# Reordering the key blocks in the score and attention matmuls, and moving the "scores finished" waits to another semaphore

A Trainium2 kernel in raw Bass, reviewed for correctness before it was run.

## The reference

~~~python
import numpy as np
import jax
import jax.numpy as jnp
def _softmax(x, axis=-1):
    return jax.nn.softmax(x, axis=axis)
def _gelu(x):
    return jax.nn.gelu(x, approximate=True)
def _silu(x):
    return jax.nn.silu(x)
def _sigmoid(x):
    return jax.nn.sigmoid(x)
def _layernorm(x, axis=-1, eps=1e-05):
    m = jnp.mean(x, axis=axis, keepdims=True)
    v = jnp.var(x, axis=axis, keepdims=True)
    return (x - m) / jnp.sqrt(v + eps)
def _scatter_add(tgt, idx, src, axis=0):
    return tgt.at[idx].add(src)
def _segment_sum(src, seg, n):
    return jax.ops.segment_sum(src, seg, n)
kernel_name = 'mk_prb_d1_jaxref_r8_c0c512'
def setup_inputs(seed: int=0):
    np.random.seed(seed)
    _w = jnp.asarray
    def _L0_attn_setup():
        import jax, jax.numpy as jnp
        import numpy as np
        BATCH, SEQ, HIDDEN = (2, 512, 512)
        HEADS, HEAD_DIM, BLOCK = (32, 128, 32)
        LAYER_IDX, N_LAYERS = (1, 32)
        EPS = 1e-05
        def _decays():
            base = 1.0 / 2.0 ** (8.0 / HEADS)
            exponent = jnp.arange(HEADS, dtype=jnp.float32) + 1.0
            factor = 1.0 - LAYER_IDX / (N_LAYERS - 1 + 1e-05) + 1e-05
            slope = (base ** exponent * factor)[:, None, None]
            r = jnp.arange(BLOCK, dtype=jnp.float32) + 1.0
            q_decay = jnp.exp(-slope * r[:, None])
            k_decay = jnp.exp(-slope * (BLOCK - r)[:, None])
            diff = r[:, None] - r[None, :]
            diag = slope[None] * diff[None, None]
            diag = jnp.where(diag >= 0, -diag, -jnp.inf)
            diag_decay = jnp.exp(diag)
            block_decay = jnp.exp(-slope * BLOCK)
            return (q_decay, k_decay, diag_decay, block_decay)
        key = jax.random.key(seed)
        ks = jax.random.split(key, 5)
        s = 0.02
        return {'hidden_states': jax.random.normal(ks[0], (BATCH, SEQ, HIDDEN), jnp.float32), 'qkv_w': jax.random.normal(ks[1], (3 * HEADS * HEAD_DIM, HIDDEN), jnp.float32) * s, 'out_w': jax.random.normal(ks[2], (HIDDEN, HEADS * HEAD_DIM), jnp.float32) * s, 'gate_w': jax.random.normal(ks[3], (HEADS * HEAD_DIM, HIDDEN), jnp.float32) * s, 'norm_w': jnp.ones((HEADS * HEAD_DIM,), jnp.float32)}
    _L0_attn_in = _L0_attn_setup()
    def _L0_ffn_setup():
        import jax, jax.numpy as jnp
        import numpy as np
        R = 16
        NUM_EXPERTS = 8
        TOP_K = 2
        LORA_ALPHA = 32
        SCALING = LORA_ALPHA / R
        key = jax.random.key(seed)
        ks = jax.random.split(key, 6)
        d_in, d_out = (512, 512)
        x = jax.random.normal(ks[0], (4, 256, d_in), dtype=jnp.float32)
        W_base = jax.random.normal(ks[1], (d_out, d_in), dtype=jnp.float32) * 0.02
        b_base = jax.random.normal(ks[2], (d_out,), dtype=jnp.float32) * 0.02
        W_router = jax.random.normal(ks[3], (NUM_EXPERTS, d_in), dtype=jnp.float32) * 0.01
        A = jax.random.normal(ks[4], (NUM_EXPERTS, R, d_in), dtype=jnp.float32) * 0.02
        B = jax.random.normal(ks[5], (NUM_EXPERTS, d_out, R), dtype=jnp.float32) * 0.02
        return {'x': x, 'W_base': W_base, 'b_base': b_base, 'W_router': W_router, 'A': A, 'B': B}
    _L0_ffn_in = _L0_ffn_setup()
    _d = {'L0_attn_hidden_states': _L0_attn_in['hidden_states'], 'L0_attn_qkv_w': _L0_attn_in['qkv_w'], 'L0_attn_out_w': _L0_attn_in['out_w'], 'L0_attn_gate_w': _L0_attn_in['gate_w'], 'L0_attn_norm_w': _L0_attn_in['norm_w'], 'L0_ffn_W_base': _L0_ffn_in['W_base'], 'L0_ffn_b_base': _L0_ffn_in['b_base'], 'L0_ffn_W_router': _L0_ffn_in['W_router'], 'L0_ffn_A': _L0_ffn_in['A'], 'L0_ffn_B': _L0_ffn_in['B']}
    _x0 = _d['L0_attn_hidden_states']
    _d['L0_attn_hidden_states'] = jax.random.normal(jax.random.fold_in(jax.random.key(seed), 1), (2, 512, 512), dtype=_x0.dtype)
    del _x0
    return _d
def reference(L0_attn_hidden_states, L0_attn_qkv_w, L0_attn_out_w, L0_attn_gate_w, L0_attn_norm_w, L0_ffn_W_base, L0_ffn_b_base, L0_ffn_W_router, L0_ffn_A, L0_ffn_B):
    def _L0_attn_ref(hidden_states, qkv_w, out_w, gate_w, norm_w):
        import jax, jax.numpy as jnp
        import numpy as np
        BATCH, SEQ, HIDDEN = (2, 512, 512)
        HEADS, HEAD_DIM, BLOCK = (32, 128, 32)
        LAYER_IDX, N_LAYERS = (1, 32)
        EPS = 1e-05
        def _decays():
            base = 1.0 / 2.0 ** (8.0 / HEADS)
            exponent = jnp.arange(HEADS, dtype=jnp.float32) + 1.0
            factor = 1.0 - LAYER_IDX / (N_LAYERS - 1 + 1e-05) + 1e-05
            slope = (base ** exponent * factor)[:, None, None]
            r = jnp.arange(BLOCK, dtype=jnp.float32) + 1.0
            q_decay = jnp.exp(-slope * r[:, None])
            k_decay = jnp.exp(-slope * (BLOCK - r)[:, None])
            diff = r[:, None] - r[None, :]
            diag = slope[None] * diff[None, None]
            diag = jnp.where(diag >= 0, -diag, -jnp.inf)
            diag_decay = jnp.exp(diag)
            block_decay = jnp.exp(-slope * BLOCK)
            return (q_decay, k_decay, diag_decay, block_decay)
        b, s, _ = hidden_states.shape
        h, d, bs = (HEADS, HEAD_DIM, BLOCK)
        nb = s // bs
        q_decay, k_decay, diag_decay, block_decay = _decays()
        qkv = jax.nn.silu(hidden_states @ qkv_w.T)
        qkv = qkv.reshape(b, s, h, 3, d)
        q = jnp.moveaxis(qkv[:, :, :, 0], 2, 1)
        k = jnp.moveaxis(qkv[:, :, :, 1], 2, 1)
        v = jnp.moveaxis(qkv[:, :, :, 2], 2, 1)
        def to_blocks(x):
            return jnp.moveaxis(x.reshape(b, h, nb, bs, d), 2, 0)
        qb, kb, vb = (to_blocks(q), to_blocks(k), to_blocks(v))
        def step(kv, blk):
            cq, ck, cv = blk
            scores = jnp.einsum('bhnd,bhmd->bhnm', cq, ck) * diag_decay
            intra = jnp.einsum('bhnm,bhmd->bhnd', scores, cv)
            inter = jnp.einsum('bhnd,bhde->bhne', cq * q_decay, kv)
            kv_next = kv * block_decay + jnp.einsum('bhnd,bhne->bhde', ck * k_decay, cv)
            return (kv_next, intra + inter)
        kv0 = jnp.zeros((b, h, d, d), hidden_states.dtype)
        _, out_blocks = jax.lax.scan(step, kv0, (qb, kb, vb))
        attn = jnp.moveaxis(out_blocks, 0, 2)
        attn = attn.reshape(b, h, s, d).transpose(0, 2, 1, 3).reshape(b, s, h * d)
        xf = attn.astype(jnp.float32)
        xf = xf * jax.lax.rsqrt(jnp.mean(xf * xf, axis=-1, keepdims=True) + EPS)
        normed = norm_w * xf.astype(attn.dtype)
        gate = jax.nn.sigmoid(hidden_states @ gate_w.T)
        return gate * normed @ out_w.T
    def _L0_ffn_ref(x, W_base, b_base, W_router, A, B):
        import jax, jax.numpy as jnp
        import numpy as np
        R = 16
        NUM_EXPERTS = 8
        TOP_K = 2
        LORA_ALPHA = 32
        SCALING = LORA_ALPHA / R
        orig_shape = x.shape
        d_in = x.shape[-1]
        x_flat = x.reshape(-1, d_in)
        logits = x_flat @ W_router.T
        probs = jax.nn.softmax(logits, axis=-1)
        topk_probs, topk_idx = jax.lax.top_k(probs, TOP_K)
        topk_probs = topk_probs / jnp.sum(topk_probs, axis=-1, keepdims=True)
        onehot = jax.nn.one_hot(topk_idx, NUM_EXPERTS, dtype=x.dtype)
        combine = jnp.einsum('nk,nke->ne', topk_probs, onehot)
        h = jnp.einsum('nd,erd->ner', x_flat, A)
        hw = h * combine[:, :, None]
        expert_out = jnp.einsum('ner,eor->no', hw, B) * SCALING
        base_out = x_flat @ W_base.T + b_base
        out = base_out + expert_out
        return out.reshape(*orig_shape[:-1], W_base.shape[0])
    x = L0_attn_hidden_states
    xn = _layernorm(x, axis=-1)
    x = x + _L0_attn_ref(xn, L0_attn_qkv_w, L0_attn_out_w, L0_attn_gate_w, L0_attn_norm_w) + _L0_ffn_ref(xn, L0_ffn_W_base, L0_ffn_b_base, L0_ffn_W_router, L0_ffn_A, L0_ffn_B)
    return x
_drawn_inputs = setup_inputs
def setup_inputs(seed=0):
    import zlib
    import numpy as np
    out = dict(_drawn_inputs(seed))
    spreads = {'L0_attn_norm_w': (1.0, 0.2)}
    factors = {'L0_ffn_b_base': 3.786}
    for name, (base, spread) in spreads.items():
        noise = np.random.default_rng([zlib.crc32(name.encode()), seed]).standard_normal(out[name].shape)
        drawn = base * np.exp(spread * noise) if base else spread * noise
        out[name] = jnp.asarray(drawn.astype(out[name].dtype))
    for name, factor in factors.items():
        out[name] = (out[name] * factor).astype(out[name].dtype)
    return out
~~~

## The kernel before

This version passed the check below.

Parts that the change does not touch are left out, as marked.

~~~python
from contextlib import ExitStack
import concourse.bass as bass
from concourse import mybir
F32 = mybir.dt.float32
F32R = mybir.dt.float32r
ALU = mybir.AluOpType
ACT = mybir.ActivationFunctionType
AX = mybir.AxisListType
P = 128
BATCH, SEQ, HID = 2, 512, 512
HEADS, D = 32, 128
KC = HID // P
TB = SEQ // P
NTB = BATCH * TB
GH = 2
GROUPS = HEADS // GH
EXPERTS, RANK, TOP_K = 8, 16, 2
ER = EXPERTS * RANK
LORA_SCALING = 32 / RANK
EPS = 1e-5
CONSTS = 5
SGS = HEADS // 4
STEPS = 8
UNITS = 8
V1, V2, QK1, QK2, G23, QK3, QK0, G01 = range(UNITS)
LAST = -UNITS
NEXT = UNITS
EV = {LAST + QK0: -1, V1: 0, V2: 1, QK1: 2, QK2: 3, QK3: 4, QK0: 5}
HEAD_OF = {LAST + QK0: 0, QK1: 1, QK2: 2, QK3: 3, QK0: 4}
UNIT_OF_HEAD = (LAST + QK0, QK1, QK2, QK3)
PRODUCT = {1: (0, 0), 2: (1, 1), 3: (6, 2), 4: (2, 6), 5: (3, 3), 6: (4, 4), 7: (5, 5)}
PIECE_OF = {1: 1, 2: 3, 3: 4, 4: 3, 5: 2, 6: 2, 7: 2}
BANK_OF = {1: "p", 2: "p", 3: "r", 4: "q", 5: "r", 6: "q", 7: "q"}
ROW = {"p": 0, "r": 0, "q": 1, "x": 1}
COL = {"p": 0, "r": 1, "q": 0, "x": 1}
BANK_AT = {(0, 0): "p", (0, 1): "r", (1, 0): "q", (1, 1): "x"}
P_LEN = tuple(SEQ - P * j for j in range(TB))
P_AT = tuple(sum(P_LEN[:j]) for j in range(TB))
P_COLS = P_AT[TB - 1]
S_ORDER = (0, 1, 3, 2)
K_COLS = (TB - 1) * P
G_AT = (0, 1, 2, 0, 2, 1, 0, 2)
G_FREE = (-4, 0, 0, 4, 4, 8, 8, 12)
SLOPES = tuple(2.0 ** (-8.0 / HEADS * (h + 1)) * (1.0 - 1 / (32 - 1 + 1e-5) + 1e-5) for h in range(HEADS))
def at_least(eng, sem, value):
    if isinstance(value, int) and value <= 0:
        return
    eng.wait_ge(sem, value)
def unit(g, i):
    return UNITS * g + i
def ev(g, i):
    return 6 * g + EV[i]
def raw_full(g, k):
    return 32 * (5 * g + (k // 2 + 2))
def weights_in(g, i):
    return raw_full(g, RAW_OF[i])
RAW_OF = {V1: 0, V2: 1, QK1: 2, QK2: 3, G23: 5, QK3: 6, QK0: 7, G01: 9, NEXT + V1: 10, NEXT + V2: 11}
RAW_WO = (4, 8)
FFN_W = (160, 162, 163, 161)
FFN_B = 164
def build(nc, x, w_chunks, norm_w, a_router, b_base, slopes, out):
    x_tok = x.rearrange("b (t p) c -> p (b t) c", p=P)
    out_tok = out.rearrange("b (t p) c -> p (b t) c", p=P)
    near_dram = nc.dram_tensor("near_dram", (HEADS, P, 2 * P), F32, kind="Internal").ap()
    hw_dram = nc.dram_tensor("hw_dram", (P, NTB * P), F32, kind="Internal").ap()
    ctx = ExitStack()
    with ctx:
        def sb(name, shape, dt=F32, at=ctx):
            return at.enter_context(nc.sbuf_tensor(name, shape, dt))
        def bank(name, n=1):
            return ctx.enter_context(nc.psum_tensor(name, [P, n, 512], F32))
        def sem(name):
            return ctx.enter_context(nc.semaphore(name))
        b_hi = sb("b_hi", [P, 3, 2, SEQ], F32R)
        b_lo = sb("b_lo", [P, 3, 2, SEQ], F32R)
        with ExitStack() as early:
            near = [sb(f"near{i}", [P, HEADS // 2, 2 * P], at=early) for i in range(2)]
        c_hi = sb("c_hi", [P, 4, 2, SEQ], F32R)
        c_lo = sb("c_lo", [P, 4, 2, SEQ], F32R)
# ... lines 80 to 102 left out
        for b in range(BATCH):
            with ExitStack() as within:
                q_hi[b] = sb(f"q_hi{b}", [P, SEQ], F32R, within)
                q_lo[b] = sb(f"q_lo{b}", [P, SEQ], F32R, within)
                k_hi[b] = sb(f"k_hi{b}", [P, K_COLS], F32R, within)
                k_lo[b] = sb(f"k_lo{b}", [P, K_COLS], F32R, within)
                q_last[b] = sb(f"q_end{b}", [P, P], at=within)
                k_last[b] = sb(f"k_end{b}", [P, P], at=within)
# ... lines 111 to 123 left out
        with ExitStack() as within:
            v_hi, v_lo, v_last = ({} for _ in range(3))
            for r in range(2):
                for b in range(BATCH):
                    v_hi[r, b] = sb(f"v_hi{r}{b}", [P, TB - 1, 256], F32R, within)
                    v_lo[r, b] = sb(f"v_lo{r}{b}", [P, TB - 1, 256], F32R, within)
                    v_last[r, b] = sb(f"v_end{r}{b}", [P, 256], at=within)
            p_hi = sb("p_hi", [P, P_COLS], F32R, within)
            p_lo = sb("p_lo", [P, P_COLS], F32R, within)
            p_last = sb("p_end", [P, P], at=within)
            g_hi = [sb(f"g_hi{i}", [P, SEQ], F32R, within) for i in range(3)]
            g_lo = [sb(f"g_lo{i}", [P, SEQ], F32R, within) for i in range(3)]
# ... lines 136 to 152 left out
        score23 = bank("score23")[:, 0, :]
        att = bank("att")[:, 0, :]
        outp = bank("outp")[:, 0, :]
        turn = [score[:, 0, :], score[:, 1, :], att, outp]
        routed = [score[:, 0, :], score[:, 1, :], att]
        first_bank = [bp, bq, br, score23]
        x_in = [sem(f"x_in{t}") for t in range(NTB)]
# ... lines 160 to 183 left out
        tab_made = sem("tab_made")
        s01, s23, mask01, mask23 = sem("s01"), sem("s23"), sem("mask01"), sem("mask23")
        phi01_done, phi2_done, plo01_done, plo2_done = sem("phi01_done"), sem("phi2_done"), sem("plo01_done"), sem("plo2_done")
        att_ready, squared, summed, gated_done = sem("att_ready"), sem("squared"), sem("summed"), sem("gated_done")
        ghi_done, glo_done, out_ready, acc_done = sem("ghi_done"), sem("glo_done"), sem("out_ready"), sem("acc_done")
        hwhi_done, hwlo_done, bthi_done, btlo_done = sem("hwhi_done"), sem("hwlo_done"), sem("bthi_done"), sem("btlo_done")
# ... lines 190 to 202 left out
        def _(sp):
# ... lines 204 to 212 left out
            def load_near(head):
                at_least(sp, mask01, 4 * head)
                at_least(sp, mask23, 4 * head)
                sp.dma_start(table[:, 0:2 * P], near_dram[bass.ds(head, 1)].rearrange("a p n -> (a p) n")).then_inc(near_in, 16)
            def unit_taken(g, i):
# ... lines 218 to 232 left out
            load_near(0)
            def body(g, first=False, final=False):
                unit_taken(g, V1)
                load_rows(0, 20 * g + 5, 20 * g + 6)
# ... lines 237 to 242 left out
                load_rows(1, 20 * g + 13, 20 * g + 17)
                if first:
                    sp.wait_ge(hwt_done, 2)
                    sp.dma_start(hw_dram, hw_t).then_inc(hw_out, 16)
                sp.wait_ge(wolo, 2 * g + 1)
                load_rows(0, 20 * g + 15, 20 * g + 16)
                unit_taken(g, G23)
                if final:
                    load_base(1, FFN_W[0], FFN_W[2])
                else:
                    load_rows(1, 20 * g + 20, 20 * g + 22)
                load_near(4 * g + 2)
                unit_taken(g, QK3)
                if final:
                    sp.wait_ge(hw_out, 16)
                    sp.dma_start(raw[0][:, :, :].rearrange("p a n -> p (a n)"), hw_dram).then_inc(raw_in[0], 16)
                    sp.wait_ge(hwlo_done, 1)
                    sp.dma_start(raw[0][:, 0:2, :], w_chunks[FFN_B:FFN_B + 1].rearrange("a p (c n) -> (a p) c n", c=2)).then_inc(raw_in[0], 16)
                    sp.wait_ge(btlo_done, 1)
                load_rows(0, 20 * g + 18, 20 * g + 19)
                unit_taken(g, QK0)
                if final:
                    load_base(1, FFN_W[1], FFN_W[3])
                else:
                    load_rows(1, 20 * g + 23, 20 * g + 27)
                load_near(4 * g + 3)
                if not final:
                    sp.wait_ge(wolo, 2 * g + 2)
                    load_v(0, 0, 20 * g + 21, 20 * g + 31, 3)
                    unit_taken(g, G01)
                    load_v(1, 1, 20 * g + 21, 20 * g + 31, 3)
                    load_near(4 * g + 4)
            body(0, first=True)
            with sp.Fori(1, SGS - 1) as g:
                body(g)
            body(SGS - 1, final=True)
            sp.wait_ge(att_ready, STEPS * (SGS - 1) + 4)
            sp.dma_start(base_b[:], b_base.rearrange("(a h) -> a h", a=1).to_broadcast([P, HID])).then_inc(bias_in, 16)
            for b in range(BATCH):
                sp.wait_ge(s23, 2 * STEPS * SGS - 2 + 2 * b)
                for t in range(TB):
                    sp.dma_start(y[b][:, t, :], x_tok[:, b * TB + t, :]).then_inc(y_in[b][t // 2], 16)
            for t in (0, 1, 4, 5, 2, 3, 6, 7):
                if t < TB:
                    sp.wait_ge(result_done, t + 1)
                else:
                    sp.wait_ge(last_done, t - TB + 1)
                sp.dma_start(out_tok[:, t, :], acc[:, t, :]).then_inc(stored, 16)
            sp.wait_ge(stored, 16 * NTB)
        @block.gpsimd
        def _(pool):
            pool.iota(diff[:], pattern=[[-1, 2 * P]], base=0, channel_multiplier=1,
                      allow_small_or_imprecise_dtypes=True).then_inc(diff_made, 1)
            pool.wait_ge(diff_made, 1)
            pool.affine_select(out=diff[:], in_=diff[:], compare_op=ALU.is_ge, fill=-1e6, base=0,
                               pattern=[[1, 2 * P]], channel_multiplier=-1).then_inc(diff_made, 1)
            pool.memset(ident[:], 0.0).then_inc(consts, 1)
            pool.wait_ge(consts, 1)
            pool.affine_select(out=ident[:], in_=ident[:], compare_op=ALU.not_equal, fill=1.0, base=0,
                               pattern=[[-1, P]], channel_multiplier=1).then_inc(consts, 1)
            pool.memset(minus_half[:], -0.5).then_inc(consts, 1)
            pool.memset(ones[:], 1.0).then_inc(consts, 1)
            pool.memset(sum_sq[:], 0.0).then_inc(consts, 1)
            pool.wait_ge(consts, CONSTS)
            def power(n, cols):
                pool.wait_ge(pow_ready, n)
                pool.tensor_tensor(rs[:, 1, cols], rs[:, 0, cols], minus_half[:, cols], ALU.pow).then_inc(pow_done, 1)
            def weights(g):
                def combine(i):
                    n = unit(g, i)
                    r = raw[RAW_OF[i] % 2]
                    pool.wait_ge(raw_in[RAW_OF[i] % 2], weights_in(g, i))
                    for j in (2, 4):
                        at_least(pool, whi[j], n)
                        at_least(pool, wlo[j], n)
                    pool.tensor_tensor(combo[:, 0, :], r[:, 2, :], r[:, 3, :], ALU.add).then_inc(combos, 1)
                    pool.tensor_tensor(combo[:, 2, :], r[:, 0, :], r[:, 2, :], ALU.subtract).then_inc(combos, 1)
                    pool.wait_ge(combos, 4 * n + 1)
                    pool.tensor_tensor(combo[:, 1, :], combo[:, 0, :], r[:, 0, :], ALU.subtract).then_inc(combos, 1)
# ... lines 322 to 329 left out
            def body(g, first=False, final=False):
# ... lines 331 to 359 left out
                def add_square(s):
                    if first and s < 0:
                        return
                    N = STEPS * g + s
                    pool.wait_ge(squared, N + 1)
                    at_least(pool, summed, N)
                    pool.tensor_tensor(sum_sq[:, s % 2, :], sum_sq[:, s % 2, :], square[:], ALU.add).then_inc(summed, 1)
                if final:
# ... lines 368 to 493 left out
            low(V2, 1)
            body(0, first=True)
            with pool.Fori(1, SGS - 1) as g:
                body(g)
            body(SGS - 1, final=True)
        @block.scalar
        def _(act):
            act.dma_start(slope[:], slopes.rearrange("(a h) -> a h", a=1).to_broadcast([P, HEADS])).then_inc(slope_in, 16)
            act.dma_start(norm[:], norm_w).then_inc(norm_in, 16)
            act.preload_act_table_set("exp_and_others")
            def copy(out_, in_, **kw):
                return act.activation(out_, in_, ACT.Copy, **kw)
            def units(g):
                def copy_m1(i):
                    n = unit(g, i)
                    act.wait_ge(m_done[1], n + 1)
                    at_least(act, free["x"], n)
                    copy(xs[:], bp).then_inc(m1_copied, 1)
                def copy_u2(i):
                    n = unit(g, i)
                    act.wait_ge(u2_made, n + 1)
                    at_least(act, c12_made, n)
                    copy(ys[:], bq).then_inc(u2_copied, 1)
                def copy_u3(i):
                    n = unit(g, i)
                    act.wait_ge(m_done[7], n + 1)
                    copy(xs[:], bq).then_inc(u3_copied, 1)
                def made(i, c):
                    n = unit(g, i)
                    if c in "pq":
                        act.wait_ge(m_done[2 if c == "p" else 4], n + 1)
                    else:
                        act.wait_ge(c22_made if c == "x" else c12_made, n + 1)
                def silu(i, c):
                    cols = slice(0, SEQ if i == V1 or (i != V2 and ROW[c] == 0) else 256 if i == V2 else K_COLS)
                    made(i, c)
                    act.activation(banks[c][:, cols], banks[c][:, cols], ACT.Silu).then_inc(silued[c], 1)
                def scored(i, b):
                    s = 2 * (HEAD_OF[i] - 1) + b
                    at_least(act, s23, 2 * (STEPS * g + s) + 2)
                def whole(i, c):
                    b = COL[c]
                    if i == V2:
                        made(i, c)
                        at_least(act, att_ready, STEPS * (g - 1) + 4 * ROW[c] + 2 + b + 1)
                        act.activation(v_last[ROW[c], b][:], banks[c][:, 256:512], ACT.Silu)
                    elif ROW[c] == 1:
                        made(i, c)
                        scored(i, b)
                        act.activation(k_last[b][:], banks[c][:, K_COLS:], ACT.Silu)
                    else:
                        act.wait_ge(silued[c], ev(g, i) + 1)
                        scored(i, b)
                        copy(q_last[b][:], banks[c][:, K_COLS:])
                def hi(i, c):
                    b = COL[c]
                    act.wait_ge(silued[c], ev(g, i) + 1)
                    if i in (V1, V2):
                        at_least(act, att_ready, STEPS * (g - 1) + 4 * ROW[c] + 2 + b + 1)
                        part = v_part(v_hi[ROW[c], b], i)
                    else:
                        part = (q_hi if ROW[c] == 0 else k_hi)[b][:]
                    copy(part, banks[c][:, 0:part.shape[-1]]).then_inc(high[c], 1)
                def gate(i, c):
                    s = {G23: 0, G01: 4, LAST + G01: -4}[i] + 2 * ROW[c] + COL[c]
                    made(i, c)
                    at_least(act, gated_done, STEPS * g + s + 1)
                    act.activation(tanh_g[:, 2 * ROW[c] + COL[c], :], banks[c], ACT.Tanh, scale=0.5).then_inc(free[c], 1)
                def weight(i, j):
                    n = unit(g, i)
                    if j in (1, 3):
                        act.wait_ge(raw_in[RAW_OF[i] % 2], weights_in(g, i))
                    else:
                        act.wait_ge(combos, 4 * n + (3 if j == 2 else 4))
                    used = n if i == QK1 else n - 1
                    for m in {1: (1,), 2: (5, 7), 3: (2, 4), 4: (3,)}[j]:
                        at_least(act, m_done[m], used)
                    copy(piece(w_hi[i % 2], j), piece_source(i, j)).then_inc(whi[j], 1)
                return copy_m1, copy_u2, copy_u3, silu, whole, hi, gate, weight
            def body(g, first=False, final=False):
# ... lines 574 to 591 left out
                def hw_high():
                    act.wait_ge(raw_in[0], raw_full(g, RAW_OF[QK3]) + 16)
                    act.wait_ge(att_ready, STEPS * g + 4)
                    copy(hw_hi[:], raw[0][:, :, :].rearrange("p a n -> p (a n)")).then_inc(hwhi_done, 1)
                def bt_high():
                    act.wait_ge(raw_in[0], raw_full(g, RAW_OF[QK3]) + 32)
                    act.wait_ge(att_ready, STEPS * g + 4)
                    copy(bt_hi[:], raw[0][:, 0:2, :].rearrange("p a n -> p (a n)")).then_inc(bthi_done, 1)
                def scale_part(t):
# ... lines 601 to 603 left out
                def out_weight(k):
                    act.wait_ge(raw_in[0], raw_full(g, RAW_WO[k]) + (32 if final and k == 1 else 0))
                    at_least(act, out_ready, 16 * g + 8 * k)
                    if first and k == 0:
                        act.wait_ge(hw_turned, 2)
                    copy(wo_hi[:, :, :].rearrange("p a n -> p (a n)"), raw[0][:, :, :].rearrange("p a n -> p (a n)")).then_inc(wohi, 1)
                def probs01(s):
                    N = STEPS * g + s
                    act.wait_ge(mask01, 2 * N + 2)
                    at_least(act, att_ready, N)
                    copy(p_hi[:, 0:P_AT[2]], score01[:, 0:P_AT[2]]).then_inc(phi01_done, 1)
                def probs2(s):
                    N = STEPS * g + s
                    act.wait_ge(mask23, 2 * N + 2)
                    at_least(act, att_ready, N)
                    copy(p_hi[:, P_AT[2]:P_COLS], score23[:, 0:P_LEN[2]]).then_inc(phi2_done, 1)
                def squares(s):
                    if first and s < 0:
                        return
                    N = STEPS * g + s
                    act.wait_ge(att_ready, N + 1)
                    at_least(act, summed, N)
                    act.activation(square[:], att, ACT.Square).then_inc(squared, 1)
                def gated_hi(s):
                    if first and s < 0:
                        return
                    N = STEPS * g + s
                    act.wait_ge(gated_done, N + 1)
                    at_least(act, out_ready, 16 * g + G_FREE[s] if s >= 0 else 16 * g - 16 + G_FREE[s])
                    copy(g_hi[G_AT[s]][:], att, scale=norm_now[:, s // 2 % 4:s // 2 % 4 + 1]).then_inc(ghi_done, 1)
                if final:
                    weight(V2, 4)
# ... lines 636 to 969 left out
            def first_q(b):
                act.wait_ge(first_ready, TB * b + 1)
                act.activation(bp, bp, ACT.Silu).then_inc(first_silu, 1)
                act.wait_ge(first_silu, 2 * b + 1)
                copy(q_last[b][:], bp[:, K_COLS:])
                copy(q_hi[b][:], bp).then_inc(first_high, 1)
            def first_k(b):
                act.wait_ge(first_ready, TB * b + 2)
                act.activation(bq[:, 0:K_COLS], bq[:, 0:K_COLS], ACT.Silu).then_inc(first_silu, 1)
                act.activation(k_last[b][:], bq[:, K_COLS:], ACT.Silu)
                act.wait_ge(first_silu, 2 * b + 2)
                copy(k_hi[b][:], bq[:, 0:K_COLS]).then_inc(first_high, 1)
            def first_gates(b, h):
                act.wait_ge(first_ready, TB * b + 3 + h)
# ... lines 984 to 1043 left out
        def _(dve):
            done = [0]
            def link(ins):
                done[0] += 1
                ins.then_inc(ln, 1)
                dve.wait_ge(ln, done[0])
            def refine(k, cols, last=None):
                v, y_, a, b = (rs[:, i, cols] for i in range(4))
                dve.wait_ge(pow_done, k)
# ... lines 1053 to 1090 left out
            def body(g, first=False, final=False):
# ... lines 1092 to 1106 left out
                def mask(s, j):
                    N = STEPS * g + s
                    if j < 2:
                        dve.wait_ge(s01, 2 * N + j + 1)
                        dve.wait_ge(tab_made, 8 * g + 2 * (s // 2) + 2)
                        dve.tensor_tensor(score[:, j, 0:P_LEN[j]], score[:, j, 0:P_LEN[j]], table[:, 0:P_LEN[j]], ALU.mult).then_inc(mask01, 1)
                    elif j == 2:
                        dve.wait_ge(s23, 2 * N + 2)
                        dve.tensor_tensor(score23[:, 0:P_LEN[2]], score23[:, 0:P_LEN[2]], table[:, 0:P_LEN[2]], ALU.mult).then_inc(mask23, 1)
                    else:
                        dve.wait_ge(s23, 2 * N + 2)
                        at_least(dve, att_ready, N)
                        dve.tensor_tensor(p_last[:], score23[:, P_LEN[2]:P_LEN[2] + P], table[:, 0:P], ALU.mult).then_inc(mask23, 1)
                def probs_lo01(s):
                    dve.wait_ge(phi01_done, STEPS * g + s + 1)
                    dve.tensor_tensor(p_lo[:, 0:P_AT[2]], score01[:, 0:P_AT[2]], p_hi[:, 0:P_AT[2]].bitcast(F32), ALU.subtract).then_inc(plo01_done, 1)
                def probs_lo2(s):
                    dve.wait_ge(phi2_done, STEPS * g + s + 1)
                    dve.tensor_tensor(p_lo[:, P_AT[2]:P_COLS], score23[:, 0:P_LEN[2]], p_hi[:, P_AT[2]:P_COLS].bitcast(F32), ALU.subtract).then_inc(plo2_done, 1)
                def gate_att(s):
                    if first and s < 0:
                        return
                    dve.wait_ge(squared, STEPS * g + s + 1)
                    if s == 0:
                        dve.tensor_copy(norm_now[:], half_norm[:, bass.ds(4 * g, 4)])
# ... lines 1132 to 1135 left out
                    at_least(dve, free[BANK_AT[slot // 2, slot % 2]], unit(g, u) + 1)
                    dve.scalar_tensor_tensor(out=att, in0=tanh_g[:, slot, :], scalar=1.0, in1=att, op0=ALU.add, op1=ALU.mult).then_inc(gated_done, 1)
                def gated_lo(s):
                    if first and s < 0:
                        return
                    dve.wait_ge(ghi_done, STEPS * g + s + 1)
                    dve.scalar_tensor_tensor(out=g_lo[G_AT[s]][:], in0=att, scalar=norm_now[:, s // 2 % 4:s // 2 % 4 + 1],
                                             in1=g_hi[G_AT[s]][:].bitcast(F32), op0=ALU.mult, op1=ALU.subtract).then_inc(glo_done, 1)
# ... lines 1144 to 1208 left out
                def mean_square(b, n):
                    cols = slice(TB * b, TB * b + TB)
                    dve.wait_ge(rms_ready, n + 1)
                    dve.tensor_scalar(rs[:, 0, cols], score23[:, cols], 1.0 / (HEADS * D), EPS, ALU.mult, ALU.add).then_inc(pow_ready, 1)
                def inverse_root(b, n):
                    refine(4 + n, slice(TB * b, TB * b + TB), root_done[b])
# ... lines 1215 to 1544 left out
            def first_lows(b):
                dve.wait_ge(first_high, 2 * b + 1)
                dve.tensor_tensor(q_lo[b][:], bp, q_hi[b][:].bitcast(F32), ALU.subtract).then_inc(first_low, 1)
                dve.wait_ge(first_high, 2 * b + 2)
                dve.tensor_tensor(k_lo[b][:], bq[:, 0:K_COLS], k_hi[b][:].bitcast(F32), ALU.subtract).then_inc(first_low, 1)
            def combo_lo(k, n):
                dve.wait_ge(t_hi_done, n)
# ... lines 1552 to 1582 left out
            make_far(0)
            body(0, first=True)
            with dve.Fori(1, SGS - 1) as g:
                body(g)
            body(SGS - 1, final=True)
        @block.tensor
        def _(pe):
            def three(out_, a_hi, a_lo, b_hi, b_lo, start, stop):
                pe.matmul(out_, a_hi, b_hi, start=start, stop=False, skip_group_check=True)
                pe.matmul(out_, a_hi, b_lo, start=False, stop=False, skip_group_check=True)
                return pe.matmul(out_, a_lo, b_hi, start=False, stop=stop, skip_group_check=True)
            def expert(to, t, half, start):
                tok, cols = slice(t * P, t * P + P), slice(256 * half, 256 * half + 256)
                return three(to, hw_hi[:, tok], hw_lo[:, tok], bt_hi[:, cols], bt_lo[:, cols], start, False)
            def product(g, i, m, by_token=False, base=False):
                n = unit(g, i)
                b = BANK_OF[m]
                hi, lo = tokens(m)
                if m in (1, 5, 6):
                    at_least(pe, free[b], n)
                else:
                    pe.wait_ge({7: u2_copied, 2: m1_copied, 4: u3_copied, 3: c22_made}[m], n + 1)
# ... lines 1605 to 1608 left out
                if base and m in (2, 3, 4):
                    pe.wait_ge(hwlo_done, 1)
                    pe.wait_ge(btlo_done, 1)
                    for t in range(2):
                        expert(banks[b][:, t * 256:t * 256 + 256], TB * COL[b] + 2 * pair + t, ROW[b], False)
                if by_token:
                    for t in range(2):
                        tok = slice((2 * pair + t) * P, (2 * pair + t + 1) * P)
                        for kc in range(2):
                            mm = three(banks[b][:, t * 256:t * 256 + 256], hi[:, kc, tok], lo[:, kc, tok],
                                       w_hi[kc][:, wi, :], w_lo[kc][:, wi, :], fresh and t == 0 and kc == 0, kc == 1)
                else:
                    for kc in range(2):
                        w = slice(kc * P, kc * P + P)
                        mm = three(banks[b], w_hi[i % 2][:, wi, w], w_lo[i % 2][:, wi, w], hi[:, kc, :], lo[:, kc, :],
                                   fresh and kc == 0, kc == 1)
                mm.then_inc(m_done[m], 1)
            def body(g, first=False, final=False):
                def prod(i, *ms):
                    for m in ms:
                        if first and i == V1 and m == 5:
                            pe.wait_ge(first_gate, 3)
                        product(g, i, m, by_token=i in (V1, V2) or (final and i >= QK0), base=final and i >= QK0)
                def scores(s):
                    N = STEPS * g + s
                    b, n = s % 2, unit(g, UNIT_OF_HEAD[s // 2])
                    for c in ("p", "q") if b == 0 else ("r", "x"):
                        at_least(pe, free[c], n + 1)
                    if first and s == 0:
                        pe.wait_ge(first_gate, TB)
                        pe.wait_ge(h_kept, 3)
                    at_least(pe, plo01_done, N)
                    for j in S_ORDER:
                        key = slice(j * P, (j + 1) * P)
                        if j == TB - 1:
                            at_least(pe, plo2_done, N)
                            pe.matmul(score23[:, P_LEN[2]:P_LEN[2] + P], k_last[b][:], q_last[b][:], start=True, stop=True,
                                      skip_group_check=True).then_inc(s23, 1)
                        else:
                            to = score23[:, 0:P_LEN[2]] if j == 2 else score[:, j, 0:P_LEN[j]]
                            three(to, k_hi[b][:, key], k_lo[b][:, key], q_hi[b][:, j * P:], q_lo[b][:, j * P:],
                                  j < 2, True).then_inc(s23 if j == 2 else s01, 1)
                def attend(s):
                    N = STEPS * g + s
                    b, r = s % 2, s // 4
                    pe.wait_ge(plo01_done, N + 1)
                    pe.wait_ge(plo2_done, N + 1)
                    at_least(pe, glo_done, N)
                    pe.wait_ge(free[BANK_AT[r, b]], unit(g, V2) + 1)
                    e = slice(s // 2 % 2 * D, s // 2 % 2 * D + D)
                    for j in range(TB - 1):
                        cols = slice(P_AT[j], P_AT[j] + P_LEN[j])
                        three(att[:, j * P:], v_hi[r, b][:, j, e], v_lo[r, b][:, j, e], p_hi[:, cols], p_lo[:, cols], j == 0, False)
                    pe.matmul(att[:, K_COLS:], v_last[r, b][:, e], p_last[:], start=False, stop=True,
                              skip_group_check=True).then_inc(att_ready, 1)
                def turn_hw(b):
                    pe.wait_ge(hw_done, b + 1)
                    at_least(pe, hwt_done, b)
                    for t in range(TB):
                        mm = pe.transpose(outp[:, t * P:t * P + P], h_keep[:, b * TB + t, 0:ER], ident[:])
                    mm.then_inc(hw_turned, 1)
                def output(*ts):
                    for t in ts:
                        if first and t < 0:
                            if t >= -2:
                                turn_hw(t + 2)
                            continue
                        if first and t == 0:
                            pe.wait_ge(hwt_done, 2)
                        pair, b = t // NTB % 2, t // TB % 2
                        pe.wait_ge(glo_done, STEPS * g + {(0, 0): 3, (0, 1): 4, (1, 0): 7, (1, 1): 0 if t < 0 else 8}[pair, b])
                        pe.wait_ge(wolo, 2 * g + pair + (1 if t >= 0 else -1))
                        last = t - 12 if final else -1
                        to = bp if last >= 0 and last % 2 else outp
                        if last < 1:
                            at_least(pe, acc_done, 16 * g + t)
                        elif last == 1:
                            pe.wait_ge(free["p"], unit(g, G01) + 1)
                        else:
                            pe.wait_ge(last_done, last - 1)
                        tok = slice(t % TB * P, t % TB * P + P)
                        for h in range(2):
                            s = (2 * pair + h) * 2 + b
                            mm = three(to, g_hi[G_AT[s]][:, tok], g_lo[G_AT[s]][:, tok], wo_hi[:, h, :], wo_lo[:, h, :],
                                       h == 0, h == 1)
                        mm.then_inc(out_ready if last < 0 else last_out, 1)
                def more_experts(u):
                    pe.wait_ge(plo01_done, STEPS * SGS)
                    pe.wait_ge(hwlo_done, 1)
                    pe.wait_ge(btlo_done, 1)
                    for t in range(2):
                        mm = expert(score[:, u, t * 256:t * 256 + 256], TB + 2 * u + t, 1, t == 0)
                    mm.then_inc(e_ready, 1)
                def rms(b, n):
                    pe.wait_ge(summed, STEPS * SGS - 1 + b)
                    pe.wait_ge(plo2_done, STEPS * SGS)
                    if n == 1:
                        pe.wait_ge(pow_ready, 4)
                    for t in range(TB):
                        mm = pe.matmul(score23[:, TB * b + t:TB * b + t + 1], sum_sq[:, b, t * P:t * P + P], ones[:],
                                       start=True, stop=True, skip_group_check=True)
                    mm.then_inc(rms_ready, 1)
                if final:
                    prod(V1, 6, 1, 5)
# ... lines 1713 to 1838 left out
            def turn_tokens(t):
# ... lines 1840 to 1842 left out
                for c in range(KC):
                    mm = pe.transpose(turn[t % 4][:, c * P:(c + 1) * P], acc[:, t, c * P:(c + 1) * P], ident[:])
                mm.then_inc(turned, 1)
            def router(t):
                pe.wait_ge(xt_done, max(t, TB + t // 3) + 1)
                at = t % 3 * (ER + EXPERTS)
                for kc in range(KC):
                    mm = pe.matmul(routed[t // 3][:, at:at + ER + EXPERTS], x_t[:, kc, t // TB, t % TB * P:t % TB * P + P], ar[:, kc, :],
                                   start=t % 3 == 0 and kc == 0, stop=kc == KC - 1, skip_group_check=True)
                mm.then_inc(h_ready, 1)
            def first_rows(r, b):
                pe.wait_ge(first_wlo, r // 2 + 1)
# ... lines 1855 to 1857 left out
                for kc in range(KC):
# ... lines 1859 to 1864 left out
                    else:
                        hi, lo = b_hi[:, 2, kc % 2, :], b_lo[:, 2, kc % 2, :]
                    mm = three(first_bank[r], first_hi[:, r // 2, at, w], first_lo[:, r // 2, at, w], hi, lo, kc == 0, kc == KC - 1)
                mm.then_inc(first_ready, 1)
            pe.wait_ge(consts, CONSTS)
            for t in range(TB):
# ... lines 1871 to 1888 left out
            pe.wait_ge(first_low, TB)
            body(0, first=True)
            with pe.Fori(1, SGS - 1) as g:
                body(g)
            body(SGS - 1, final=True)
def kernel(L0_attn_hidden_states, L0_attn_qkv_w, L0_attn_out_w, L0_attn_gate_w, L0_attn_norm_w,
           L0_ffn_W_base, L0_ffn_b_base, L0_ffn_W_router, L0_ffn_A, L0_ffn_B):
# ... lines 1896 to 1921 left out
    }
    nc = bacc.Bacc("TRN2", target_bir_lowering=False, num_devices=1)
    arrays = {n: np.ascontiguousarray(a) for n, a in ins.items()}
    args = [nc.dram_tensor(n, a.shape, mb.dt.from_np(a.dtype), kind="ExternalInput").ap() for n, a in arrays.items()]
    args.append(nc.dram_tensor("out", (BATCH, SEQ, HID), F32, kind="ExternalOutput").ap())
# ... lines 1927 to 1930 left out
~~~

## The change

The change issues each step's four key blocks in the order 0, 3, 2, 1, both when the scores are formed and when the attention output is accumulated. The fp32 diagonal block then sits in the middle of the stream, and a wide fp32r block comes last. Block 1 now ends a step's scores, so the two places that treat the end of `scores` as permission to reuse the q and k buffers wait on `s01` instead of `s23`. The attention group still starts with block 0, and `att_ready` is raised by the last block's final matmul.

~~~diff
--- before.py
+++ after.py
@@ -36,9 +36,9 @@
 BANK_AT = {(0, 0): "p", (0, 1): "r", (1, 0): "q", (1, 1): "x"}
 P_LEN = tuple(SEQ - P * j for j in range(TB))
 P_AT = tuple(sum(P_LEN[:j]) for j in range(TB))
 P_COLS = P_AT[TB - 1]
-S_ORDER = (0, 1, 3, 2)
+S_ORDER = (0, 3, 2, 1)
 K_COLS = (TB - 1) * P
 G_AT = (0, 1, 2, 0, 2, 1, 0, 2)
 G_FREE = (-4, 0, 0, 4, 4, 8, 8, 12)
 SLOPES = tuple(2.0 ** (-8.0 / HEADS * (h + 1)) * (1.0 - 1 / (32 - 1 + 1e-5) + 1e-5) for h in range(HEADS))
@@ -278,9 +278,9 @@
             body(SGS - 1, final=True)
             sp.wait_ge(att_ready, STEPS * (SGS - 1) + 4)
             sp.dma_start(base_b[:], b_base.rearrange("(a h) -> a h", a=1).to_broadcast([P, HID])).then_inc(bias_in, 16)
             for b in range(BATCH):
-                sp.wait_ge(s23, 2 * STEPS * SGS - 2 + 2 * b)
+                sp.wait_ge(s01, 2 * STEPS * SGS - 2 + 2 * b)
                 for t in range(TB):
                     sp.dma_start(y[b][:, t, :], x_tok[:, b * TB + t, :]).then_inc(y_in[b][t // 2], 16)
             for t in (0, 1, 4, 5, 2, 3, 6, 7):
                 if t < TB:
@@ -529,9 +529,9 @@
                     made(i, c)
                     act.activation(banks[c][:, cols], banks[c][:, cols], ACT.Silu).then_inc(silued[c], 1)
                 def scored(i, b):
                     s = 2 * (HEAD_OF[i] - 1) + b
-                    at_least(act, s23, 2 * (STEPS * g + s) + 2)
+                    at_least(act, s01, 2 * (STEPS * g + s) + 2)
                 def whole(i, c):
                     b = COL[c]
                     if i == V2:
                         made(i, c)
@@ -1655,13 +1655,16 @@
                     pe.wait_ge(plo2_done, N + 1)
                     at_least(pe, glo_done, N)
                     pe.wait_ge(free[BANK_AT[r, b]], unit(g, V2) + 1)
                     e = slice(s // 2 % 2 * D, s // 2 % 2 * D + D)
-                    for j in range(TB - 1):
+                    for j in S_ORDER:
                         cols = slice(P_AT[j], P_AT[j] + P_LEN[j])
-                        three(att[:, j * P:], v_hi[r, b][:, j, e], v_lo[r, b][:, j, e], p_hi[:, cols], p_lo[:, cols], j == 0, False)
-                    pe.matmul(att[:, K_COLS:], v_last[r, b][:, e], p_last[:], start=False, stop=True,
-                              skip_group_check=True).then_inc(att_ready, 1)
+                        if j == TB - 1:
+                            pe.matmul(att[:, K_COLS:], v_last[r, b][:, e], p_last[:], start=False, stop=False, skip_group_check=True)
+                        else:
+                            mm = three(att[:, j * P:], v_hi[r, b][:, j, e], v_lo[r, b][:, j, e], p_hi[:, cols], p_lo[:, cols],
+                                       j == S_ORDER[0], j == S_ORDER[-1])
+                    mm.then_inc(att_ready, 1)
                 def turn_hw(b):
                     pe.wait_ge(hw_done, b + 1)
                     at_least(pe, hwt_done, b)
                     for t in range(TB):
~~~

## The check

The check is the build for the chip, then a run in the instruction-level simulator with its race detector on. The run must end, and the outputs must be finite and agree with the reference within bounds. The ways it can end:

A. it passes
B. a data race: two accesses to the same memory (SBUF, PSUM or DRAM) that nothing orders, a PSUM bank conflict among them
C. a semaphore race: a wait that different increments can meet, or an increment or clear that is not ordered with a wait and can change what the wait sees
D. deadlock or hang: instructions wait on each other for ever, whether the build finds the cycle, the simulator stops, or the run times out
E. NaN or inf turns up in an output or on the way
F. wrong values: finite, but they differ from the reference by more than the check allows
G. a read of memory that was never written or still holds another tile's data, or an access out of bounds
H. the build refuses the kernel: no space, an operand or instruction that the hardware rules do not allow, or a check of the builder such as low-precision accumulation
I. the chip stops the program with an error

## The review, before the run

**score23 bank (highest risk in a reorder).** Block 3 uses `start=True`. Block 2 uses `j < 2`, which is False, and relies on block 3 having just cleared the bank's written-bits. In (0, 3, 2, 1), block 3 still precedes block 2. Block 2's first matmul therefore overwrites and the next two add. Blocks 0 and 1 have `start=True` in their own banks. Safe.

**att bank.** Block 0 comes first with `j == S_ORDER[0]` and covers all 512 columns, so every bit is set. Blocks 3, 2 and 1 then add at columns 384, 256 and 128. Only the order of the sum changes. `mm` is not assigned in the block 3 branch, but the last iteration is block 1. `mm.then_inc(att_ready, 1)` thus sits on the last matmul, one increment per step. `stop` now marks columns 128 onward. The old code marked only 384 onward, with the group check skipped, so nothing depends on it.

**Semaphore counts.** Per step, `s01` gets two increments (block 0, then block 1) and `s23` gets two (block 3, then block 2).
- `mask(s, 0)` and `mask(s, 1)` wait for 2N+1 and 2N+2, which still mean blocks 0 and 1.
- The other masks wait for `s23` at 2N+2, after both score23 writes.

**Reuse of q and k.** After the change `s23` reaches 2N+2 before block 1 has read `k_hi`, `k_lo`, `q_hi` and `q_lo`, so the old waits would have been too early.
- `scored` now waits for `s01` at 2(STEPS·g+s)+2, which only block 1 of that step can supply.
- SP waits for 126 and 128. These are the ends of step 62 (batch 0) and step 63 (batch 1), the last readers of each batch.
- Earlier matmuls are covered because PE matmuls finish in program order. The old code leaned on the same rule.
- The low halves of q and k need the high halves, which follow `whole` and its `scored`.
- No other shown wait uses `s23` as the end of a step.

**Score bank reuse.** `plo01_done` at N is waited for before the loop, so blocks 0 and 1 are covered wherever they fall. `plo2_done` at N is still waited for at block 3, ahead of both score23 writes. While PE writes block 1, DVE may mask score23, which is another bank. No bank conflict.

**p_last and the V tiles.** `attend` waits for `plo2_done` at N+1. This follows `probs2`, which needs both `mask23` increments, so `p_last` is written before block 3 is used early. `mask(s, 3)` and the V2 writers wait on `att_ready`, which is still raised at the end.

**Deadlock (the place that deserves least trust).** Block 1 of step N now lies behind `at_least(pe, plo2_done, N)`; before, it did not.
- A cycle needs DVE to place `mask(s, 1)` before `probs_lo2(s-1)`, or ACT to place something that needs `s01` at 2N+2 before `probs2(s-1)`.
- For ACT, `probs01(s)` waits for `att_ready` at N. That needs `attend(s-1)`, hence `plo2_done` at N, so `probs2(s-1)` must already come first.
- `scored` waits for the same point in PE order as before, so it adds no edge.
- For DVE, the call order is in lines left out. Putting `mask(s, 1)` ahead of `probs_lo2(s-1)` would hold up `attend(s-1)`, so it is an unlikely schedule. The change adds no edge for `mask(s, 0)` there.

**Shapes, dtypes, numerics.** Slices and operands are unchanged. The fp32 matmul was already mixed with fp32r in this group. No new tile or uninitialised read appears.

Chances: A 84%, B 4%, C 1%, D 8%, E 0.5%, F 1%, G 0.5%, H 0.5%, I 0.5%.

Forecast: A

## The result

The version passed the check. It also gave the right result on a Trainium2 chip.

## An earlier try

An earlier version of this change failed with a data race:

~~~text
RaceCondition: Single-core race (core 0)
WRITE(k_hi1) without proper synchronization with prior op READ(k_hi1) which is PE instruction #483, but this WRITE is only synchronized with PE instructions through #481.
Prior Instruction I-4771 :  PE Matmult out=[dt.float32@score_set+512:[[1024, 128], [1, 384]]] in=[dt.float32r@q_lo1_set+128:[[512, 128], [1, 384]], dt.float32r@k_hi1_set+128:[[384, 128], [1, 128]]] start_tensor_calc=False stop_tensor_calc=False tile_size=(128, 128) tile_position=(0, 0) 
Current Instruction I-1464 : ACT Activation wait:S[silued_x]>=4 out=[dt.float32r@k_hi1_set:[[384, 128], [1, 384]]] in=[dt.float32@xs_set:[[512, 128], [1, 384]], 0, 1, 0] func=ActivationFunctionType.Copy  update:S[high_x]++1
~~~

From that version to this one:

~~~diff
--- before.py
+++ after.py
@@ -273,19 +273,19 @@
                     load_v(1, 1, 20 * g + 21, 20 * g + 31, 3)
                     load_near(4 * g + 4)
             body(0, first=True)
             with sp.Fori(1, SGS - 1) as g:
                 body(g)
             body(SGS - 1, final=True)
             sp.wait_ge(att_ready, STEPS * (SGS - 1) + 4)
             sp.dma_start(base_b[:], b_base.rearrange("(a h) -> a h", a=1).to_broadcast([P, HID])).then_inc(bias_in, 16)
             for b in range(BATCH):
-                sp.wait_ge(s23, 2 * STEPS * SGS - 2 + 2 * b)
+                sp.wait_ge(s01, 2 * STEPS * SGS - 2 + 2 * b)
                 for t in range(TB):
                     sp.dma_start(y[b][:, t, :], x_tok[:, b * TB + t, :]).then_inc(y_in[b][t // 2], 16)
             for t in (0, 1, 4, 5, 2, 3, 6, 7):
                 if t < TB:
                     sp.wait_ge(result_done, t + 1)
                 else:
                     sp.wait_ge(last_done, t - TB + 1)
                 sp.dma_start(out_tok[:, t, :], acc[:, t, :]).then_inc(stored, 16)
             sp.wait_ge(stored, 16 * NTB)
@@ -524,19 +524,19 @@
                         act.wait_ge(m_done[2 if c == "p" else 4], n + 1)
                     else:
                         act.wait_ge(c22_made if c == "x" else c12_made, n + 1)
                 def silu(i, c):
                     cols = slice(0, SEQ if i == V1 or (i != V2 and ROW[c] == 0) else 256 if i == V2 else K_COLS)
                     made(i, c)
                     act.activation(banks[c][:, cols], banks[c][:, cols], ACT.Silu).then_inc(silued[c], 1)
                 def scored(i, b):
                     s = 2 * (HEAD_OF[i] - 1) + b
-                    at_least(act, s23, 2 * (STEPS * g + s) + 2)
+                    at_least(act, s01, 2 * (STEPS * g + s) + 2)
                 def whole(i, c):
                     b = COL[c]
                     if i == V2:
                         made(i, c)
                         at_least(act, att_ready, STEPS * (g - 1) + 4 * ROW[c] + 2 + b + 1)
                         act.activation(v_last[ROW[c], b][:], banks[c][:, 256:512], ACT.Silu)
                     elif ROW[c] == 1:
                         made(i, c)
                         scored(i, b)
~~~

## Which parts matter

Each of these was run through the same check:

- the change without its part at lines 40 to 40 (from `S_ORDER = (0, 1, 3, 2)`) of the kernel before: failed with a data race ("RaceCondition: Single-core race (core 0) / WRITE(k_end1) without proper synchronization with prior op READ(k_end1) which is PE instruction #481, but this WRITE is only synchronized with PE instructions through #480. / Prior Instruction I-4769 :  PE Matmult wait:S[plo2_done]>=3 out=[dt.float32@score23_set+256:[[512, 128], [1, 128]]] in=[dt.float32@q_end1_set:[[128, 128], [1, 128]], dt.float32@k_end1_set:[[128, 128], [1, 128]]] start_tensor_calc=True stop_tensor_calc=True tile_size=(128, 128) tile_position=(0, 0)  update:S[s23]++1")
- the change without its part at lines 282 to 282 (from `sp.wait_ge(s23, 2 * STEPS * SGS - 2 + 2 * b)`) of the kernel before: failed with a data race ("RaceCondition: Single-core race (core 0) / WRITE(y0) without proper synchronization with prior op READ(q_hi0) which is PE instruction #5420, but this WRITE is only synchronized with PE instructions through #5417. The current op is SDMA packets on HWDGE queue of SP (qSPDynamicHW) engines 0,1,2,3,4,5,6,7,8,9,10,11,12,13,14,15 (#211 on engine 0). / Prior Instruction I-6918 :  PE Matmult out=[dt.float32@score_set+512:[[1024, 128], [1, 384]]] in=[dt.float32r@q_hi0_set+128:[[512, 128], [1, 384]], dt.float32r@k_lo0_set+128:[[384, 128], [1, 128]]] start_tensor_c")
- the change without its part at lines 1659 to 1663 (from `for j in range(TB - 1):`) of the kernel before: passed the check

## Why

**What ends a step's scores.** `scores` issues ten matmuls: three for each of blocks 0, 1 and 2, and one for block 3. In (0, 1, 3, 2) the last one belongs to block 2 and raises `s23`. In (0, 3, 2, 1) it belongs to block 1 and raises `s01`. Permission to overwrite q and k must follow that last matmul.

**ACT's reuse of q and k.** The line `at_least(act, s01, 2 * (STEPS * g + s) + 2)` is met only by block 1 of that step. The runs decide how this would break.
- The earlier try had the new order with waits still on `s23`. It failed on `k_hi1`: the write was ordered only through PE #481, while #483 still read the buffer.
- Its `wait:S[silued_x]>=4` gives `ev` = 3, so g = 0 and i = QK2. Then s = 2·(2−1)+1 = 3, and the threshold is 8.
- In that order, step 3 ends with block 2 at #479 to #481 and block 1 at #482 to #484. The threshold of 8 on `s23` is met at #481. The matmul at #483 is block 1's hi·lo product, the last reader of `k_hi1`.
- The converse run kept (0, 1, 3, 2) with the waits on `s01`. It failed on `k_end1` at #481, block 3, with synchronisation only through #480, the end of block 1. Its `wait:S[plo2_done]>=3` confirms step 3.

So the order and the semaphore must move together. With both changed, `s01` reaches 8 at #484, the same place in PE order where `s23` reached it before.

**SP's loads into `y`.** The wait is `s01` at 126 for batch 0, the end of step 62, and 128 for batch 1, the end of step 63. The run that left this wait on `s23` failed: `WRITE(y0)` was ordered through #5417, while #5420, block 1's last product, still read `q_hi0`. The three missing instructions are block 1.

**score23.** Block 2 passes `j < 2`, which is False, as its `start`. Block 3's `start=True` in the same bank must come first, and it still does. With block 2 first, step 0 would add to what earlier work left in the bank, because `first_rows` writes `score23` through `first_bank` and sets its bits; later steps would rest on the clear made by block 3 of the step before (not run). The Trainium skill's PSUM page gives the rule: a write without the first flag accumulates where the bit is set.

**att.** Block 0 carries `j == S_ORDER[0]` and covers all 512 columns, so later blocks add in any order. `mm.then_inc(att_ready, 1)` lands on the last matmul only because the order does not end with block 3, whose branch does not assign `mm`. An order that ended there would signal before block 3 was done (not run). The run without the attention reorder passed, so this part is not needed for a correct result.

**Deadlock.** Block 1 now lies behind `at_least(pe, plo2_done, N)`. A DVE order that put `mask(s, 1)` ahead of `probs_lo2(s-1)` would have closed a cycle (not run). The checked run ended, so the order in the lines left out does not do that.

**Not settled.** The failing runs each report one race. They do not show why step 1 was not reported first, nor which other buffers would have raced. No timing is shown, so any gain in speed is open.

## On a chip

This version also gave the right result on a Trainium2 chip, so the simulator pass is borne out for that run. By the Trainium skill's PSUM page the chip raises no error for mistaken accumulation flags, so on the chip only a comparison of values, as made here, would show such a mistake.

## The review in hindsight

The forecast was right. The deciding step was "after the change `s23` reaches 2N+2 before block 1 has read `k_hi`, `k_lo`, `q_hi` and `q_lo`, so the old waits would have been too early". The earlier try and the run with SP's old wait failed in just that way, at `k_hi1` and `q_hi0`.

The check of SP's numbers, 126 for step 62 and 128 for step 63, also holds. The missing order in the SP run is exactly the three matmuls of block 1.

The statement that `scored` "waits for the same point in PE order as before" can be confirmed by counting: the last matmul of step 3 is #484 in both orders.

The deadlock part found the one new edge and said what DVE order would close it. It left 8% because that order stands in lines not shown, which was fair.

One point was left short. The review noted that `mm` is unassigned in the block 3 branch and that block 1 is last, but did not say that the code depends on the order not ending with block 3.

## What to carry to other kernels

When instructions on one engine are reordered, find every wait elsewhere that uses one of their semaphores to mean "all of them are done", and move it to whichever semaphore the new last instruction raises. This rests on the engine finishing its instructions in program order, as PE matmuls do; DMAs issued from one engine do not. Equal counts do not help: here both semaphores gain two per step, and in the new order `s23` left block 1 unordered. Count the instructions between the signalling one and the last reader of each buffer. In a shared PSUM bank, also check that the matmul with the start flag still precedes those without it.
